# A change to a kernel

A Trainium2 kernel in raw Bass. Each change is traced through the code before it is run; then its result is given, and at the end why.

## The inputs

From the reference program:

~~~python
kernel_name = 'mk_xattn_ffn_d4_seqx_r8_6013e8'
~~~

The reference program's inputs, by name, type and shape:

~~~text
x: float32 [8, 256, 128]
ctx_768: float32 [8, 256, 96]
mask_1x1xSxS2_bk0: bool [1, 1, 256, 256]
mask_BxS2_bf1: bool [8, 256]
L0_xattn_ln_gamma: float32 [128]
L0_xattn_ln_beta: float32 [128]
L0_xattn_Wq: float32 [128, 1024]
L0_xattn_Wkv: float32 [96, 2048]
L0_xattn_Wo: float32 [1024, 128]
L0_xattn_bo: float32 [128]
L0_ffn_gate_w: float32 [128, 8]
L0_ffn_ew1: float32 [8, 128, 256]
L0_ffn_ew2: float32 [8, 128, 256]
L0_ffn_ew3: float32 [8, 256, 128]
L0_ffn_sw1: float32 [128, 256]
L0_ffn_sw2: float32 [128, 256]
L0_ffn_sw3: float32 [256, 128]
L1_xattn_Wq: float32 [128, 128]
L1_xattn_Wk: float32 [128, 96]
L1_xattn_Wv: float32 [128, 96]
L1_xattn_Wo: float32 [128, 128]
L1_ffn_switch_w: float32 [128, 8]
L1_ffn_switch_b: float32 [8]
L1_ffn_w1: float32 [8, 128, 512]
L1_ffn_b1: float32 [8, 512]
L1_ffn_w2: float32 [8, 512, 128]
L1_ffn_b2: float32 [8, 128]
L2_xattn_Wq: float32 [128, 128]
L2_xattn_bq: float32 [128]
L2_xattn_Wk: float32 [96, 128]
L2_xattn_bk: float32 [128]
L2_xattn_Wv: float32 [96, 128]
L2_xattn_bv: float32 [128]
L2_ffn_gate_w: float32 [8, 128]
L2_ffn_w1: float32 [8, 352, 128]
L2_ffn_w3: float32 [8, 352, 128]
L2_ffn_w2: float32 [8, 128, 352]
L3_xattn_g_norm: float32 [128]
L3_xattn_null_kv: float32 [2, 64]
L3_xattn_Wq: float32 [128, 1024]
L3_xattn_Wkv: float32 [96, 2048]
L3_xattn_Wout: float32 [1024, 128]
L3_xattn_g_out: float32 [128]
L3_ffn_W_fc: float32 [512, 128]
L3_ffn_b_fc: float32 [512]
L3_ffn_A_fc: float32 [16, 128]
L3_ffn_B_fc: float32 [512, 16]
L3_ffn_W_proj: float32 [128, 512]
L3_ffn_b_proj: float32 [128]
L3_ffn_A_proj: float32 [16, 512]
L3_ffn_B_proj: float32 [128, 16]
~~~

## The kernel

This version passes the check below. Parts that the changes do not touch are left out, as marked.

~~~python
from contextlib import ExitStack
import numpy as np
import concourse.bass as bass
from concourse import mybir
F32 = mybir.dt.float32
BF16 = mybir.dt.bfloat16
F16 = mybir.dt.float16
U32 = mybir.dt.uint32
U8 = mybir.dt.uint8
ALU = mybir.AluOpType
ACT = mybir.ActivationFunctionType
AX = mybir.AxisListType
RMAX = bass.bass_isa.ReduceOp.max
P = 128
B, S, D = 8, 256, 128
T = B * S
NT = T // P
DC = 96
# ... lines 19 to 26 left out
        self.n, self.nh, self.dh, self.scale = n, nh, dh, scale
        self.pieces, self.mask, self.null = pieces, mask, null
class FeedForward:
    def __init__(self, n, E, routed, FT, last, gated, k):
        self.n, self.E, self.routed, self.FT, self.last, self.gated, self.k = n, E, routed, FT, last, gated, k
        self.U = (8 if n == 1 else E) * FT
class Counted:
    def __init__(self, sem, base):
        self.sem, self.base = sem, base
class Ring:
    def __init__(self, filled, act, dve):
        self.filled, self.act, self.dve = filled, act, dve
class AttentionSems:
    def __init__(self, c):
        self.ring = Ring(c["filled"], c["act"], c["dve"])
        self.scores, self.negmax, self.exp, self.turn = c["scores"], c["negmax"], c["exp"], c["turn"]
        self.pt = [c["pt0"], c["pt1"]]
        self.av, self.norm, self.stats, self.yn = c["av"], c["norm"], c["stats"], c["yn"]
        self.vhigh, self.vlow = c["vhigh"], c["vlow"]
        self.ctxb, self.qm, self.ostats, self.onorm = c["ctxb"], c["qm"], c["ostats"], c["onorm"]
# ... lines 47 to 49 left out
        self.stats, self.yn, self.lnf, self.lne = c["stats"], c["yn"], c["lnf"], c["lne"]
# ... lines 51 to 58 left out
FFN = [
    FeedForward(n=0, E=9, routed=8, FT=2, last=128, gated=True, k=2),
    FeedForward(n=1, E=9, routed=8, FT=4, last=128, gated=False, k=1),
# ... lines 62 to 105 stand in the diff
        if i < A.nh:
            st += [("scores", i), ("softmax", i)]
# ... lines 108 to 114 left out
def kind_steps(A, kinds):
    if kinds == "single":
        return single_schedule(A)
# ... lines 118 to 126 stand in the diff
        st.append(("gate", 0))
# ... lines 128 to 142 left out
def build(nc, a, out):
    ctx = ExitStack()
    with ctx:
        def sb(name, shape, dt=F32):
            return ctx.enter_context(nc.sbuf_tensor(name, shape, dt))
# ... lines 148 to 151 left out
        xnT = sb("xnT", [P, T])
        ctxT = sb("ctxT", [DC, T])
# ... lines 154 to 162 left out
        headmask = sb("headmask", [P, 16])
# ... lines 164 to 181 left out
        pen = sb("pen", [P, 2])
# ... lines 183 to 191 stand in the diff
        Pm = sb("Pm", [P, 2, 512])
        PTs = sb("PTs", [P, 4, 512])
        PTf = PTs[:, :, :].rearrange("p u s -> p (u s)")
        PTh = PTf[:, 0:1024].bitcast(F16).rearrange("p (u s) -> p u s", s=512)
        PTl = PTf[:, 1024:2048].bitcast(F16).rearrange("p (u s) -> p u s", s=512)
# ... lines 197 to 203 stand in the diff
        sn16 = sb("sn16", [16, S])
# ... lines 205 to 207 left out
        xnew = sb("xnew", [P, 4, D])
# ... lines 209 to 213 left out
        yn = sb("yn", [P, 4, D])
# ... lines 215 to 287 left out
        dve_chain = sem("dve_chain")
        out_written = sem("out_written")
        def ring(tag):
# ... lines 291 to 303 left out
        def counted(names, tag, layers):
# ... lines 305 to 307 left out
            for counts in layers:
                out.append({n: Counted(sems[n], total[n]) for n in names})
# ... lines 310 to 312 left out
        def att_counts(A):
            nh, nb = (A.nh, 1) if A.n == 2 else (A.nh * B, B)
            kinds = ["single"] if A.n == 2 else ["prologue", "first"] + ["mid"] * (B - 2) + ["last", "epilogue"]
            fills = sum(s[0] in FILLS for k in kinds for s in kind_steps(A, k))
# ... lines 317 to 323 stand in the diff
            return dict(h=F.U * NCH, silu=F.U * NCH if F.gated else 0, g=F.U * NCH, y=F.E * NCH, acc=F.E * NCH,
                        stats=NCH, yn=NCH if F.n < 3 else 0, lnf=NCH if F.n < 3 else 0,
# ... lines 326 to 328 left out
        def need(eng, s, value):
            if not isinstance(value, int) or value > 0:
                if isinstance(s, Counted):
                    eng.wait_ge(s.sem, s.base + value)
                else:
                    eng.wait_ge(s, value)
        def plain(eng):
            eng.sem_inc(waits_met[eng.engine], 1)
# ... lines 337 to 343 left out
        def ring_base(A, b, kinds):
            per = BATCH_FILLS[A.n]
            n0 = sum(s[0] in FILLS for s in att_prologue(A))
# ... lines 347 to 367 stand in the diff
        def v_of(A, kinds, parity):
# ... lines 369 to 371 left out
        def v_done(A, b, kinds, m, parity):
            before = 0 if kinds == "prologue" else len(v_of(A, "prologue", parity))
# ... lines 374 to 376 left out
        def batches(eng, A, body):
# ... lines 378 to 381 left out
            body(0, "first")
# ... lines 383 to 389 stand in the diff
                body(c, False)
# ... lines 391 to 394 left out
                 counted(list(ffn_counts(FFN[0])), "ffn_", [ffn_counts(F) for F in FFN])]
# ... lines 396 to 407 stand in the diff
            return last
# ... lines 409 to 414 left out
        AWk = {0: L0Wkv[:, 0:1024], 1: w1T[0:DC, 128:256], 2: w2a[0:DC, 128:256], 3: L3Wkv[:, 0:1024]}
# ... lines 416 to 423 stand in the diff
        PREP2 = [("n1", j) for j in range(6)] + [("n3", j) for j in range(6)] + [("n2", e) for e in range(8)]
# ... lines 425 to 453 left out
        def att_evac(A, move, kind, k, b, kinds, src):
            if kind == "q" and A.dh == 64:
                Q4 = Qz[:, :, :].rearrange("p (g u) s -> p g u s", u=2)
                v = src[:, :].rearrange("p (g s) -> p g s", s=S)
# ... lines 458 to 471 stand in the diff
            if kind == "v":
                return move(Vx2[:, 4 * k:4 * k + 4, 0:128], src[:, :].rearrange("p (t e) -> p t e", e=128))
            if kind == "sn":
# ... lines 475 to 489 stand in the diff
            return move(xnT[:, bass.ts(c, CH)], bank[6][:, :], gain)
        block = ctx.enter_context(nc.Block())
        @block.sync
        def _(sp):
# ... lines 494 to 548 left out
            sp.wait_ge(prep[2].filled, len(PREP2))
# ... lines 550 to 564 left out
        def _(pool):
# ... lines 566 to 572 left out
            link(pool.affine_select(out=ident[:, :], in_=ident[:, :], compare_op=ALU.not_equal, fill=1.0,
                                    base=0, pattern=[[-1, P]], channel_multiplier=1))
# ... lines 575 to 582 left out
            link(pool.affine_select(out=headmask[:, :], in_=headmask[:, :], compare_op=ALU.is_ge, fill=0.0,
                                    base=0, pattern=[[-8, 16]], channel_multiplier=1))
            link(pool.affine_select(out=headmask[:, :], in_=headmask[:, :], compare_op=ALU.is_ge, fill=0.0,
                                    base=7, pattern=[[8, 16]], channel_multiplier=-1))
            pool.memset(Qz[:, :, :], 0.0)
            pool.memset(On[:, :, 1024:1152], 0.0).then_inc(consts_ready, 1)
            count0 = [0]
            def normalise(n, stats_sem, value, yn_sem, scale, offset, turned, chain, at=0):
# ... lines 591 to 619 left out
            def attention(A):
# ... lines 621 to 623 left out
                if A.n == 3:
# ... lines 625 to 628 left out
                    pool.memset(On[:, :, 1024:1152], 0.0).then_inc(prep3_zero, 1)
                if A.n == 2:
                    pool.memset(Vx2[:, :, 128], 1.0).then_inc(zeroed, 1)
                if A.n == 3:
                    pool.wait_ge(prep3_rows, 1)
                    pool.partition_all_reduce(vmaxall[:, 3:4], vmax[:, 3:4], P, RMAX)
# ... lines 635 to 645 stand in the diff
                            need(pool, s.stats, h + 1)
                            pool.tensor_copy(x[:, 2 * h:2 * h + 2, :], xnew[:, 0:2, :])
# ... lines 648 to 680 stand in the diff
                        n[0] += 1
# ... lines 682 to 684 left out
                def own_norm(b, kinds):
                    chain = chain_at(b, kinds, 0)
                    need(pool, s.ostats, b + 1)
                    plain(pool)
                    chain(pool.tensor_scalar(ve[:, 2:4], mvo[:, :, 1], 1.0, EPS, ALU.mult, ALU.add))
                    chain(pool.tensor_tensor(rstd[:, 2:4], ve[:, 2:4], neghalf[:, 0:2], ALU.pow))
                    plain(pool)
                    pool.tensor_scalar(on1[:, 0, :], osb[:, 0, :], mvo[:, 0, 0:1], rstd[:, 2:3],
                                       ALU.subtract, ALU.mult)
                    chain(pool.tensor_scalar(on1[:, 1, :], osb[:, 1, :], mvo[:, 1, 0:1], rstd[:, 3:4],
                                             ALU.subtract, ALU.mult))
                    pool.tensor_tensor(on2[:, 0, :], on1[:, 0, :], gout_bc[:, :], ALU.mult)
                    pool.tensor_tensor(on2[:, 1, :], on1[:, 1, :], gout_bc[:, :],
                                       ALU.mult).then_inc(s.onorm.sem, 1)
                def tail(b, kinds):
                    chain = chain_at(b, kinds, links - 2 if A.null else 0)
                    need(pool, s.stats, b + 1)
                    pool.tensor_copy(x[:, bass.ds(b * 2, 2), :], xnew[:, 0:2, :])
                    normalise(2, s.stats, b + 1, s.yn, 1.0, EPS, None, chain)
# ... lines 704 to 707 left out
            def feed_forward(F):
                s = ffn_s[F.n]
                start = count[0]
                def body(c, first):
                    if first is None:
                        return
                    n = [0]
                    def chain(ins):
                        n[0] += 1
                        ins.then_inc(pool_chain, 1)
                        pool.wait_ge(pool_chain, c * 2 + (start + n[0]))
                    need(pool, s.stats, c + 1)
                    pool.tensor_copy(x[:, bass.ds(c * 4, 4), :], xnew[:, :, :])
                    twice = F.n == 2
                    normalise(4, s.stats, c + 1, s.yn, 1.0 + EPS if twice else 1.0,
                              EPS * EPS if twice else EPS, None, chain)
# ... lines 724 to 733 left out
        def _(act):
            def move(dst, src, gain=None, bias=None):
                if bias is not None:
                    return act.activation(dst, src, ACT.Identity, bias=bias, scale=1.0 if gain is None else gain)
                if gain is None or isinstance(gain, float):
                    return act.activation(dst, src, ACT.Copy, scale=1.0 if gain is None else gain)
                return act.activation(dst, src, ACT.Identity, scale=gain)
            for n, (kind, k) in enumerate(SETUP):
                if n % 2 == 0:
                    act.wait_ge(setup.filled, n + 1)
                    setup_evac(move, kind, k, bank_of(n)).then_inc(setup.act, 1)
            boundary(act, "act", 1)
            def attention(A):
                s = att_s[A.n]
                if A.n in prep:
                    r = prep[A.n]
                    for n, (kind, k) in enumerate(PREP2 if A.n == 2 else PREP3):
                        if n % 2 == 0:
                            act.wait_ge(r.filled, n + 1)
# ... lines 753 to 755 left out
                def body(b, kinds):
                    nh = A.nh
                    for kind, k, m, base in steps(A, b, kinds):
                        if kind == "softmax":
                            need(act, s.negmax, b * nh + (k + 1))
                            need(act, s.turn, b * nh + (k - 1))
                            if A.null:
                                act.activation(pn[:, :, k], dn[:, k % 4, :], ACT.Exp)
                            for qt in range(2):
                                last = act.activation(Pm[:, k % 2, qt * S:(qt + 1) * S],
                                                      bank[k % 2][:, qt * S:(qt + 1) * S], ACT.Exp,
                                                      bias=negm[:, k % 4, qt:qt + 1])
                            last.then_inc(s.exp.sem, 1)
                        elif kind == "turn" and (A.n != 2 or k % 2 == 0):
                            need(act, s.turn, b * nh + (k + 1))
                            need(act, s.av, b * nh + (k - 3))
                            move((PTs if A.n == 2 else PTh)[:, k % 4, :],
                                 bank[2 + k % 2][:, :]).then_inc(s.pt[0].sem, 1)
                        elif kind == "v" and A.n != 2 and m % 2:
                            need(act, s.ring.filled, b * BATCH_FILLS[A.n] + (m + 1))
                            v_high(A, move, k, bank_of(m)).then_inc(s.vhigh.sem, 1)
                        elif kind == "v" and A.n != 2:
                            need(act, s.vlow, b * v_count(A, 0) + v_done(A, b, kinds, m, 0))
                            act.sem_inc(s.ring.act.sem, 1)
                        elif kind in FILLS and m % 2 == 0:
                            need(act, s.ring.filled, b * BATCH_FILLS.get(A.n, 0) + (m + 1))
                            att_evac(A, move, kind, k, b, kinds, bank_of(m)).then_inc(s.ring.act.sem, 1)
                batches(act, A, body)
            def feed_forward(F):
                s = ffn_s[F.n]
                def body(c, first):
# ... lines 787 to 829 left out
        def _(pe):
            def mm(o, l, r, start=True, stop=True):
                return pe.matmul(o, l, r, start=start, stop=stop)
            def turn(o, i):
                n = i.shape[0]
                return pe.transpose(o, i, ident[0:n, 0:n])
            pe.wait_ge(consts_ready, 2)
            for n, (kind, k) in enumerate(SETUP):
                ps = bank_of(n)
# ... lines 839 to 858 left out
                last.then_inc(setup.filled, 1)
# ... lines 860 to 893 left out
            def attention(A):
                s = att_s[A.n]
                Wq, Wk, Wv = AWq[A.n], AWk[A.n], AWv[A.n]
                if A.n in prep:
                    r = prep[A.n]
                    loaded(pe, "l2f" if A.n == 2 else "l3")
                    for n, (kind, k) in enumerate(PREP2 if A.n == 2 else PREP3):
                        if n >= 2:
                            pe.wait_ge(r.dve if n % 2 else r.act, n // 2)
                        prep_fill(kind, k, bank_of(n)).then_inc(r.filled, 1)
# ... lines 904 to 914 left out
                per = BATCH_FILLS.get(A.n, 0)
                def fills_read(b, m):
# ... lines 917 to 948 stand in the diff
                    elif kind == "sn":
                        plain(pe)
                        last = mm(ps[0:16, 0:S], Wn, xnT[:, bass.ts(bw, S)])
                    elif kind == "snt":
                        fills_read(b, m)
# ... lines 954 to 980 stand in the diff
                            last = turn(ps[:, t * P:(t + 1) * P], yn[:, at + t, :])
                    last.then_inc(s.ring.filled.sem, 1)
                def body(b, kinds):
# ... lines 984 to 993 stand in the diff
                                if A.mask == "full":
# ... lines 995 to 1001 stand in the diff
                            if A.n == 2:
# ... lines 1003 to 1009 left out
                            last.then_inc(s.turn.sem, 1)
                        elif kind == "av":
                            if A.n == 2:
                                need(pe, s.pt[k % 2], k // 2 + 1)
                                need(pe, s.norm, k - 1)
                                for qt in range(2):
                                    for kt in range(2):
                                        last = mm(bank[4 + k % 2][:, qt * S:qt * S + 129],
                                                  PTs[:, k % 4, kt * S + qt * P:kt * S + (qt + 1) * P],
                                                  Vx2[:, 2 * k + kt, :], kt == 0, kt == 1)
# ... lines 1020 to 1027 stand in the diff
                                    r = (k % 2) * 2 + qt
                                    for kt in range(2):
# ... lines 1030 to 1036 stand in the diff
                            fill(kind, k, b, kinds, m, bank_of(m))
                batches(pe, A, body)
            def feed_forward(F):
# ... lines 1040 to 1062 left out
                def ln(c):
# ... lines 1064 to 1067 left out
                def body(c, first):
# ... lines 1069 to 1074 left out
                    for kind, k in ffn_schedule(F, first):
                        if kind == "gate" and k == 0:
                            need(pe, s.lne, 0 if first else c - 1)
                            plain(pe)
                            mm(bank[6][0:8, :], gw, xc).then_inc(s.gt.sem, 1)
# ... lines 1080 to 1135 left out
        def _(dve):
# ... lines 1137 to 1141 left out
            def move(dst, src, gain=None, bias=None):
                if gain is None and bias is None:
                    return dve.tensor_copy(dst, src)
                if bias is None:
                    return dve.tensor_scalar(dst, src, gain, None, ALU.mult)
                if gain is None:
                    return dve.tensor_scalar(dst, src, bias, None, ALU.add)
                return dve.tensor_scalar(dst, src, gain, bias, ALU.mult, ALU.add)
# ... lines 1150 to 1164 left out
            for n, (kind, k) in enumerate(SETUP):
# ... lines 1166 to 1168 left out
                if n % 2:
                    dve.wait_ge(setup.filled, n + 1)
# ... lines 1171 to 1191 left out
            dve.tensor_scalar(bqs[:, :], vecT[:, V_BQ:V_BQ + 1], ATT[2].scale, None,
                              ALU.mult).then_inc(consts_ready_dve, 1)
# ... lines 1194 to 1196 left out
            def prep3_operands():
# ... lines 1198 to 1204 left out
                dve.tensor_copy(NVflat[64:128, 1:128:18],
                                nv_col[64:128, 0:1].to_broadcast([64, 8])).then_inc(prep3_done, 1)
# ... lines 1207 to 1214 left out
                for i, w in enumerate((fcn, prn)):
                    link(dve.tensor_scalar(w, w, rqs[:, i:i + 1], ROUND, ALU.mult, ALU.add))
                    link(dve.tensor_scalar(w, w, -ROUND, 127.0, ALU.add, ALU.min))
                    dve.tensor_scalar(w, w, -128.0, qsc[:, i:i + 1], ALU.max, ALU.mult).then_inc(prep3_done, 1)
            def attention(A):
# ... lines 1220 to 1222 left out
                if A.n in prep:
                    r = prep[A.n]
                    for n, (kind, k) in enumerate(PREP2 if A.n == 2 else PREP3):
                        if n % 2:
# ... lines 1227 to 1239 stand in the diff
                    n = [0]
                    def chain(ins):
# ... lines 1242 to 1245 left out
                        dve.wait_ge(dve_chain, b * per_links + (first_off(kinds) + n[0]))
                    for kind, k, m, base in steps(A, b, kinds):
                        if kind == "softmax":
                            need(dve, s.scores, b * nh + (k + 1))
# ... lines 1250 to 1255 stand in the diff
                                                  ALU.subtract).then_inc(s.negmax.sem, 1)
# ... lines 1257 to 1262 left out
                        elif kind == "v" and A.n != 2 and m % 2:
                            need(dve, s.vhigh, b * v_count(A, 1) + v_done(A, b, kinds, m, 1))
                            v_low(A, dve, k, bank_of(m)).then_inc(s.ring.dve.sem, 1)
# ... lines 1266 to 1273 left out
                        elif kind == "norm" and A.n == 2:
# ... lines 1275 to 1282 left out
                            last.then_inc(s.norm.sem, 1)
                            need(dve, s.norm, k + 1)
                            chain(dve.tensor_tensor(xnew[:, 0:2, :], rtmp[:, 0:2, :], x[:, 2 * k:2 * k + 2, :],
# ... lines 1286 to 1293 stand in the diff
                                pnv = pn[:, :, 2 * p:2 * p + 2].rearrange("p q h -> p h q")
# ... lines 1295 to 1304 left out
                            dve.tensor_tensor(dst.rearrange("p q (h e) -> p h q e", h=2), o[:, :, :, 0:A.dh],
# ... lines 1306 to 1315 stand in the diff
                                stats(osb, 2, chain, s.ostats.sem, mvo)
                            else:
                                if A.n == 0:
                                    dve.tensor_tensor(rtmp[:, 0:2, :], ps, bopen[:, :, :],
# ... lines 1320 to 1339 stand in the diff
                used = {}
                def first_off(kinds):
                    if kinds == "prologue":
                        return start
# ... lines 1344 to 1350 stand in the diff
                    count[0] = start + used["prologue"] + used["first"] + (B - 2) * used["mid"] + used["last"] + used["epilogue"]
            def feed_forward(F):
                s = ffn_s[F.n]
                per_links = {0: 11, 1: 8, 2: 11, 3: 0}[F.n]
                start = count[0]
                used = []
                def body(c, first):
# ... lines 1358 to 1360 left out
                    def chain(ins):
                        n[0] += 1
                        ins.then_inc(dve_chain, 1)
                        dve.wait_ge(dve_chain, c * per_links + (start + n[0]))
                    for kind, k in ffn_schedule(F, first):
# ... lines 1366 to 1396 left out
                        elif kind == "gate" and k == 2:
                            need(dve, s.gx, c + 1)
                            if F.k == 1:
                                chain(dve.tensor_reduce(gs[:, :], ge[:, :, :], AX.X, ALU.add))
                                chain(dve.reciprocal(gr[:, :], gs[:, :]))
                                dve.tensor_tensor(wpad[:, :, 0:8], oh0[:, :, :],
                                                  gr[:, :].unsqueeze(2).to_broadcast([P, 4, 8]),
                                                  ALU.mult).then_inc(s.w.sem, 1)
# ... lines 1405 to 1417 left out
                        elif kind == "up" and F.gated:
# ... lines 1419 to 1423 left out
                            dve.tensor_tensor(G[0:M, u % (2 * F.FT), :], sg[0:M, u % 2, :],
                                              bank[2 + u % 2][0:M, :], ALU.mult).then_inc(s.g.sem, 1)
# ... lines 1426 to 1445 left out
                        elif kind == "fin":
                            need(dve, s.acc, c * F.E + F.E)
                            if F.n == 3:
                                dve.tensor_tensor(x[:, bass.ds(c * 4, 4), :], acc[:, :, :],
                                                  x[:, bass.ds(c * 4, 4), :], ALU.add).then_inc(s.stats.sem, 1)
# ... lines 1451 to 1478 left out
~~~

## The check

Each version is built for the chip and then run in the instruction-level simulator with its race detector on. The run must end, and the outputs must be finite and agree with the reference within bounds. A version can fail by a data race, a semaphore race, a deadlock, NaN or inf, wrong values, a read of memory that it has not written, or a refusal by the build. The simulator fills memory that was never written with NaN and refuses most reads of bytes that still belong to an earlier tile. The race detector takes semaphore waits and drains, with what follows from them, as order. Queue order serves between TensorE's matmuls and transposes, except in the row-tile case below; on another engine it does not order a compute instruction's write after an earlier compute instruction's read, whatever the distance. It also counts as data races, when nothing orders them, two engines on one PSUM bank and 32-partition quadrant, reads included; two matmuls from different row tiles of one tiling mode into one bank and quadrant; and two Pool instructions in which different Q7 cores both read or both write the same 16 partitions, the cores being counted from each operand's start partition. A wait on an engine's compute instruction covers its earlier compute instructions. Most reads of SBUF or PSUM bytes last written under another tensor's name are refused, padding included.

## Change 1, to the kernel above

~~~diff
--- before.py
+++ after.py
@@ -62,44 +62,51 @@
     FeedForward(n=2, E=8, routed=8, FT=3, last=96, gated=True, k=2),
     FeedForward(n=3, E=1, routed=0, FT=4, last=128, gated=False, k=0),
 ]
-BATCH_FILLS = {0: 18, 1: 6, 3: 22}
+BATCH_FILLS = {0: 18, 1: 4, 3: 22}
+WIDE = {0: [("q", 3)], 1: [("k", 3)], 3: [("v", 1)], 4: [("v", 3)], 5: [("outT", -1)],
+        6: [("wo", 0), ("resid", 0), ("q", 0)], 7: [("k", 0)], 8: [("outT", 0)], 9: [("q", 1)],
+        10: [("k", 1)], 11: [("v", 0)], 12: [("v", 2), ("outT", 1), ("ln", 0)], 13: [("q", 2)],
+        14: [("k", 2)], 15: [("outT", 2)]}
+WIDE_NULL = {0: [("q", 3)], 1: [("k", 3)], 3: [("v", 1)], 4: [("v", 3), ("outT", -1)],
+             5: [("outN", 0), ("turns", 0)], 6: [("wo", 0), ("resid", 0), ("q", 0)], 7: [("k", 0)], 8: [("outT", 0)],
+             9: [("q", 1)], 10: [("k", 1)], 11: [("v", 0), ("resid2", 0)], 12: [("v", 2), ("outT", 1)],
+             13: [("q", 2), ("sn", 0)], 14: [("k", 2)],
+             15: [("ln", 0), ("outT", 2), ("snt", 0)]}
+NARROW = {4: [("outT", -1)], 6: [("wo", 0), ("resid", 0)], 12: [("ln", 0), ("turns", 0)]}
+PREVIOUS = [("outT", -1), ("outN", 0), ("wo", 0), ("resid", 0), ("resid2", 0), ("ln", 0)]
+OWN = [("q", 3), ("k", 3), ("v", 1), ("v", 3)]
+def head_steps(i):
+    st = [("scores", i), ("softmax", i)] if i < 16 else []
+    st += [("turn", i - 1)] if i < 17 else []
+    st += [("low", i - 2)] if i < 18 else []
+    st.append(("av", i - 3))
+    if (i - 3) % 2:
+        st.append(("norm", (i - 3) // 2))
+    return st
 def att_schedule(A, first, last):
+    table = WIDE_NULL if A.null else WIDE if A.pieces >= 8 else NARROW
     st = []
     for i in range(A.nh):
-        st += [("scores", i), ("softmax", i)]
-        if i >= 1:
-            st.append(("turn", i - 1))
-        if i >= 2:
-            st.append(("low", i - 2))
-        if i >= 3:
-            st.append(("av", i - 3))
-            if (i - 3) % 2:
-                st.append(("norm", (i - 3) // 2))
-        if i == 4 and not first and A.null:
-            st.append(("resid2", 0))
-        if i == 7 and not first:
-            st.append(("ln", 0))
-        if A.pieces >= 8 and i in (8, 12):
-            st.append(("outT", i // 4 - 2))
-    wide = A.pieces >= 8
-    q = [] if last else [("q", j) for j in range(4 if wide else 1)]
-    k = [] if last else [("k", j) for j in range(4 if wide else 1)]
-    v = [] if last else [("v", j) for j in range(4 if wide else 1)]
-    sn = [] if last or not A.null else [("sn", 0), ("snt", 0)]
-    st += [("low", 14), ("av", 13), ("norm", 6)] + q[:2] + [("turn", 15)] + q[2:] + [("low", 15)]
-    if wide:
-        st.append(("outT", 2))
-    st += [("av", 14)] + k[:2] + [("av", 15), ("norm", 7)] + k[2:] + sn
-    st += [("outT", 3), ("outT", 4)] if A.null else [("outT", 3 if wide else 0)]
-    if A.null:
-        return st + [("wo", 0), ("resid", 0), ("wo", 1)] + v
-    return st + (v[:1] or [("wo", 1)]) + [("wo", 0), ("resid", 0)] + v[1:]
+        st += [(kind, k) for kind, k in head_steps(i) if k >= 0 or not first]
+        for step in table.get(i, []):
+            if step in PREVIOUS:
+                if not first:
+                    st.append(step)
+            elif step in OWN or step[0] in ("outT", "turns") or not last:
+                st.append(step)
+    return st
 def att_prologue(A):
-    wide = A.pieces >= 8
-    n = 4 if wide else 1
-    st = [("q", j) for j in range(n)] + [("k", j) for j in range(n)]
-    st += [("sn", 0), ("snt", 0)] if A.null else []
-    return st + [("v", j) for j in range(n)]
+    if A.n == 1:
+        return [(kind, j) for kind in "qkv" for j in range(4)] + [("turns", 0)]
+    st = [(kind, j) for j in range(3) for kind in "qk"]
+    return st + ([("sn", 0), ("snt", 0), ("v", 0), ("v", 2)] if A.null else [("v", 0), ("v", 2), ("turns", 0)])
+def att_epilogue(A):
+    st = []
+    for i in range(16, 19):
+        st += [(kind, k - 16 if kind != "norm" else k - 8) for kind, k in head_steps(i)]
+    st.append(("outT", -1))
+    return st + ([("outN", 0), ("turns", 0)] if A.null else []) + PREVIOUS[2:4] + (
+        [("resid2", 0)] if A.null else []) + [("ln", 0)]
 def single_schedule(A):
     st = [("q", j) for j in range(4)] + [("k", j) for j in range(4)] + [("v", j) for j in range(4)]
     for i in range(A.nh + 4):
@@ -118,9 +125,9 @@
     if kinds == "prologue":
         return att_prologue(A)
     if kinds == "epilogue":
-        return ([("resid2", 0)] if A.null else []) + [("ln", 0)]
+        return att_epilogue(A)
     return att_schedule(A, kinds == "first", kinds == "last")
-FILLS = ("q", "k", "v", "sn", "snt", "outT", "wo", "ln")
+FILLS = ("q", "k", "v", "sn", "snt", "outT", "outN", "wo", "ln", "turns")
 def ffn_schedule(F, first):
     st = []
     if F.k:
@@ -183,9 +190,9 @@
         neghalf = sb("neghalf", [P, 4])
         Qz = sb("Qz", [P, 16, S])
         kT = sb("kT", [P, 8, S])
-        VxF = sb("VxF", [P, 2208])
-        VxH = VxF[:, 0:1104].bitcast(F16)
-        VxL = VxF[:, 1104:2208].bitcast(F16)
+        VxF = sb("VxF", [P, 2304])
+        VxH = VxF[:, 0:1152].bitcast(F16)
+        VxL = VxF[:, 1152:2304].bitcast(F16)
         vscale = sb("vscale", [P, 4])
         vmax = sb("vmax", [P, 4])
         vmaxall = sb("vmaxall", [P, 4])
@@ -197,7 +204,6 @@
         On = sb("On", [P, 2, 9 * P])
         OT = sb("OT", [P, 9, S])
         ctxb = sb("ctxb", [DC, S])
-        QTs = sb("QTs", [P, S])
         negm = sb("negm", [P, 4, 2])
         rden = sb("rden", [P, 2, 2, 2])
         den = sb("den", [P, 2, 2, 2])
@@ -317,7 +323,7 @@
             vfills = [m % 2 for k in kinds if A.n != 2 for kind, j, m, _ in steps(A, 0, k) if kind == "v"]
             return dict(vhigh=sum(vfills), vlow=len(vfills) - sum(vfills), filled=fills, act=(fills + 1) // 2, dve=fills // 2, scores=nh, negmax=nh, exp=nh,
                         turn=nh, pt0=nh // 2 if A.n == 2 else nh, pt1=nh // 2 if A.n == 2 else nh, av=nh, norm=nh if A.n == 2 else nh // 2, stats=B,
-                        yn=B, ctxb=0 if A.n == 2 else B, qm=nh if A.n == 1 else 0,
+                        yn=B, ctxb=B if A.dh == 64 else 0, qm=4 * B if A.n == 1 else 0,
                         ostats=B if A.null else 0, onorm=B if A.null else 0)
         def ffn_counts(F):
             routed = NCH if F.k else 0
@@ -347,21 +353,20 @@
             if kinds == "first":
                 return n0
             f0 = sum(s[0] in FILLS for s in att_schedule(A, True, False))
-            assert f0 + 1 == per, (A.n, f0)
             return n0 + f0 - per
         def steps(A, b, kinds):
             st = kind_steps(A, kinds)
             if kinds in ("single", "prologue"):
                 base = 0
             elif kinds == "epilogue":
-                base = ring_base(A, b, "last") + sum(s[0] in FILLS for s in kind_steps(A, "last"))
+                base = ring_base(A, b, "last") + sum(s[0] in FILLS for s in kind_steps(A, "last")) - BATCH_FILLS[A.n]
             else:
                 base = ring_base(A, b, kinds)
                 if kinds == "mid":
                     assert sum(s[0] in FILLS for s in st) == BATCH_FILLS[A.n], (A.n, st)
             n = base
             for kind, k in st:
-                if kind == "wo" and k == 0:
+                if kind in ("wo", "snt"):
                     assert n % 2 == 1, (A.n, kinds, n)
                 yield kind, k, n, base
                 n += kind in FILLS
@@ -383,7 +388,7 @@
             with eng.Fori(1, B - 1) as b:
                 body(b, "mid")
             body(B - 1, "last")
-            body(B - 1, "epilogue")
+            body(B, "epilogue")
         def chunks(eng, F, body):
             body(0, True)
             with eng.Fori(1, NCH) as c:
@@ -396,12 +401,17 @@
         Vx2 = VxF[:, 0:16 * 129].rearrange("p (t e) -> p t e", e=129)
         def Vheads(A, kt, part):
             e = A.dh + 1
-            return part[:, kt * 1104:kt * 1104 + 16 * e].rearrange("p (h e) -> p h e", e=e)
+            at = 1152 if A.dh == 64 else 16 * e
+            return part[:, kt * at:kt * at + 16 * e].rearrange("p (h e) -> p h e", e=e)
+        def Vhead(A, b, kt, h, part):
+            if A.dh == 64:
+                return Vheads(A, kt, part)[:, h, :]
+            return part[:, bass.ds(b * 288 + (kt * 144 + 9 * h), 9)]
         def v_parts(A, k, src):
             if A.dh == 64:
                 return [((k // 2, slice(8 * (k % 2), 8 * (k % 2) + 8)), src[:, :].rearrange("p (h e) -> p h e", e=64))]
-            return [((kt, slice(0, 16)), src[:, kt * 128:kt * 128 + 128].rearrange("p (h e) -> p h e", e=8))
-                    for kt in range(2)]
+            return [((4 * k + t, slice(0, 16)), src[:, t * 128:t * 128 + 128].rearrange("p (h e) -> p h e", e=8))
+                    for t in range(4)]
         def v_high(A, move, k, src):
             for (kt, hs), v in v_parts(A, k, src):
                 last = move(Vheads(A, kt, VxH)[:, hs, 0:A.dh], v, vscale[:, A.n:A.n + 1])
@@ -416,8 +426,9 @@
         AWv = {0: L0Wkv[:, 1024:2048], 1: w1T[0:DC, 256:384], 2: w2a[0:DC, 256:384],
                3: L3Wkv[:, 1024:2048]}
         AWo = {0: L0Wo, 1: w1T[:, 384:512].rearrange("p (c d) -> p c d", d=D), 3: L3Wo}
-        def keys_of(A, h):
-            return kT[:, h // 2, :] if A.dh == 64 else kT[:, 0, :] if A.n == 1 else kT[:, h, :]
+        kTall = kT[:, :, :].rearrange("p h s -> p (h s)")
+        def keys_of(A, b, h):
+            return kT[:, h // 2, :] if A.dh == 64 else kTall[:, bass.ts(b, S)] if A.n == 1 else kT[:, h, :]
         def bank_of(n):
             return bank[6 + n % 2]
         SETUP = [("ctx", j) for j in range(4)] + [("vec", 0), ("l1w", 0)] + [("ln", j) for j in range(4)]
@@ -458,14 +469,12 @@
                 move(Q4[0:64, 2 * k:2 * k + 2, 0, :], v[0:64], A.scale)
                 return move(Q4[64:128, 2 * k:2 * k + 2, 1, :], v[64:128], A.scale)
             if kind == "q" and A.n == 1:
-                return move(QTs[:, :], src[:, 0:S], A.scale)
+                return move(xnT[:, k * 512:(k + 1) * 512], src[:, :], A.scale)
             if kind == "q":
                 return move(Qz[:, 2 * k:2 * k + 2, :].rearrange("p h s -> p (h s)"), src[:, :], A.scale,
                             bqs[:, 0:1])
-            if kind == "k" and A.dh == 64:
+            if kind == "k" and A.n != 2:
                 return move(kT[:, 2 * k:2 * k + 2, :].rearrange("p h s -> p (h s)"), src[:, :])
-            if kind == "k" and A.n == 1:
-                return move(kT[:, 0, :], src[:, 0:S])
             if kind == "k":
                 return move(kT[:, 2 * k:2 * k + 2, :].rearrange("p h s -> p (h s)"), src[:, :], None,
                             vecT[:, V_BK:V_BK + 1])
@@ -475,15 +484,15 @@
                 return move(sn16[:, :], src[0:16, 0:S], -A.scale)
             if kind == "snt":
                 return move(nsn[:, :, :].rearrange("p q h -> p (q h)"), src[:, 0:32])
-            if kind == "outT" and A.dh == 64 and k < 4:
-                return move(OT[:, 2 * k:2 * k + 2, :].rearrange("p c s -> p (c s)"), src[:, :])
-            if kind == "outT":
+            if kind == "outT" and A.dh == 64:
+                g = k % 4
+                return move(OT[:, 2 * g:2 * g + 2, :].rearrange("p c s -> p (c s)"), src[:, :])
+            if kind in ("outT", "outN"):
                 return move(OT[:, 8 if A.null else 0, :], src[:, 0:S])
-            if kind == "wo":
-                assert k == 1
+            if kind == "turns":
                 return move(scrap[:, :], src[:, 0:1])
             assert kind == "ln"
-            bl = k if A.n == 2 else b if kinds == "epilogue" else b - 1
+            bl = k if A.n == 2 else b - 1
             return move(xnT[:, bass.ts(bl, S)], src[:, 0:S])
         def ffn_ln_evac(F, move, c):
             gain = vecT[:, V_GNORM:V_GNORM + 1] if F.n == 2 else None
@@ -635,11 +644,13 @@
                     pool.partition_all_reduce(amx, am, P, RMAX).then_inc(prep3_max, 1)
                 start = count[0]
                 a_, c_ = (1.0 + EPS, EPS * EPS) if A.n == 3 and False else (1.0, EPS)
-                def masks(bw):
-                    plain(pool)
-                    for h in range(16):
-                        pool.tensor_scalar(Qz[:, h, :], QTs[:, :], headmask[:, h:h + 1], None,
-                                           ALU.mult).then_inc(s.qm.sem, 1)
+                def masks(b, bw):
+                    for h in range(0, 16, 4):
+                        if b is not None:
+                            need(pool, s.scores, b * 16 + (h + 4))
+                        pool.tensor_tensor(
+                            Qz[:, h:h + 4, :], xnT[:, bass.ts(bw, S)].unsqueeze(1).to_broadcast([P, 4, S]),
+                            headmask[:, h:h + 4].unsqueeze(2).to_broadcast([P, 4, S]), ALU.mult).then_inc(s.qm.sem, 1)
                 def body(b, kinds):
                     if A.n == 2:
                         for h in range(A.nh):
@@ -648,33 +659,27 @@
                             need(pool, s.ring.filled, 12 + h - 1)
                             normalise(2, s.stats, h + 1, s.yn, 1.0, EPS, None, link, 2 * (h % 2))
                         return
+                    if A.n == 1 and kinds == "prologue":
+                        need(pool, s.ring.act, 1)
+                        masks(None, 0)
+                        return
                     if kinds == "prologue":
                         pool.tensor_copy(ctxb[:, :], ctxT[:, 0:S]).then_inc(s.ctxb.sem, 1)
-                        if A.n == 1:
-                            need(pool, s.ring.act, 1)
-                            masks(0)
                         return
-                    if kinds == "epilogue":
+                    if A.n != 1 and kinds in ("first", "mid"):
+                        m = [m for kind, k, m, _ in steps(A, b, kinds) if (kind, k) == ("v", 3)][0]
+                        need(pool, s.ring.filled, b * BATCH_FILLS[A.n] + (m + 1))
+                        pool.tensor_copy(ctxb[:, :], ctxT[:, bass.ts(b + 1, S)]).then_inc(s.ctxb.sem, 1)
+                    if A.n == 1 and kinds == "first":
+                        need(pool, s.ring.act, 2)
+                        need(pool, s.ring.dve, 2)
+                        masks(0, 1)
+                    if A.n == 1 and kinds == "mid":
+                        masks(b, b + 1)
+                    if kinds != "first":
                         if A.null:
-                            tail(b, kinds)
-                        return
-                    at = {n: (k, m, base) for n, (k, m, base) in (
-                        (kind, (k, m, base)) for kind, k, m, base in steps(A, b, kinds))}
-                    base = at["scores"][2]
-                    if kinds != "last":
-                        need(pool, s.ring.filled, b * BATCH_FILLS[A.n] + base if A.n != 2 else base)
-                        pool.tensor_copy(ctxb[:, :], ctxT[:, bass.ts(b + 1, S)]).then_inc(s.ctxb.sem, 1)
-                    if A.null:
-                        if kinds != "first":
-                            tail(b - 1, kinds)
-                        own_norm(b, kinds)
-                        return
-                    if A.n == 1 and kinds != "last":
-                        m = [m for kind, k, m, _ in steps(A, b, kinds) if kind == "q"][0]
-                        reader = s.ring.dve if m % 2 else s.ring.act
-                        need(pool, reader, b * (BATCH_FILLS[1] // 2) + m // 2 + 1)
-                        masks(b + 1)
-                    tail(b, kinds)
+                            own_norm(b - 1, kinds)
+                        tail(b - 1, kinds)
                 def chain_at(b, kinds, off):
                     n = [0]
                     def chain(ins):
@@ -917,32 +922,24 @@
                     need(pe, s.ring.act, b * (per // 2) + (m + 1) // 2)
                     need(pe, s.ring.dve, b * (per // 2) + m // 2)
                 def fill(kind, k, b, kinds, m, ps):
-                    bw = 0 if kinds in ("prologue", "single") else b + 1
+                    bw = 0 if kinds in ("prologue", "single") else b if (kind, k) in OWN else b + 1
                     need(pe, s.ring.dve if m % 2 else s.ring.act, b * (per // 2) + m // 2)
                     if kind == "q" and A.dh == 64:
                         for g in range(2):
                             hp = 2 * k + g
                             last = mm(ps[:, g * S:(g + 1) * S], Wq[:, hp * P:(hp + 1) * P], xnT[:, bass.ts(bw, S)])
-                    elif kind == "q" and A.n == 1:
-                        last = mm(ps[:, 0:S], Wq, xnT[:, bass.ts(bw, S)])
                     elif kind == "q":
                         last = mm(ps[:, :], Wq, xnT[:, k * 512:(k + 1) * 512])
                     elif kind == "k" and A.dh == 64:
                         for g in range(2):
                             hp = 2 * k + g
                             last = mm(ps[:, g * S:(g + 1) * S], Wk[:, hp * P:(hp + 1) * P], ctxT[:, bass.ts(bw, S)])
-                    elif kind == "k" and A.n == 1:
-                        last = mm(ps[:, 0:S], Wk, ctxT[:, bass.ts(bw, S)])
                     elif kind == "k":
                         last = mm(ps[:, :], Wk, ctxT[:, k * 512:(k + 1) * 512])
                     elif kind == "v" and A.dh == 64:
                         need(pe, s.ctxb, bw + 1)
                         last = mm(ps[:, :], ctxb[:, (k // 2) * P:(k // 2 + 1) * P],
                                   Wv[:, (k % 2) * 512:(k % 2 + 1) * 512])
-                    elif kind == "v" and A.n == 1:
-                        need(pe, s.ctxb, bw + 1)
-                        for kt in range(2):
-                            last = mm(ps[:, kt * P:(kt + 1) * P], ctxb[:, kt * P:(kt + 1) * P], Wv)
                     elif kind == "v":
                         for t in range(4):
                             last = mm(ps[:, t * P:(t + 1) * P], ctxT[:, (4 * k + t) * P:(4 * k + t + 1) * P], Wv)
@@ -954,27 +951,27 @@
                         plain(pe)
                         for qt in range(2):
                             last = turn(ps[:, qt * 16:(qt + 1) * 16], sn16[:, qt * P:(qt + 1) * P])
-                    elif kind == "outT" and A.dh == 64 and k < 4:
+                    elif kind == "outT" and A.dh == 64:
                         need(pe, s.norm, b * 8 + (2 * k + 2))
                         for c in range(2):
                             for qt in range(2):
-                                last = turn(ps[:, c * S + qt * P:c * S + (qt + 1) * P],
-                                            On[:, qt, (2 * k + c) * P:(2 * k + c + 1) * P])
-                    elif kind == "outT":
-                        need(pe, s.norm, b * 8 + 8)
+                                at = (2 * (k % 4) + c) * P
+                                last = turn(ps[:, c * S + qt * P:c * S + (qt + 1) * P], On[:, qt, at:at + P])
+                    elif kind in ("outT", "outN"):
+                        need(pe, s.norm, b * 8)
                         c = 8 if A.null else 0
                         for qt in range(2):
                             last = turn(ps[:, qt * P:(qt + 1) * P], On[:, qt, c * P:(c + 1) * P])
-                    elif kind == "wo" and k == 0:
+                    elif kind == "wo":
                         fills_read(b, m)
                         for qt in range(2):
                             for c in range(A.pieces):
                                 last = mm(ps[:, qt * P:(qt + 1) * P], OT[:, c, qt * P:(qt + 1) * P],
                                           AWo[A.n][:, c, :], c == 0, c == A.pieces - 1)
-                    elif kind == "wo":
+                    elif kind == "turns":
                         last = turn(ps[:, 0:P], ident[:, :])
                     else:
-                        bl = (k if A.n == 2 else b if kinds == "epilogue" else b - 1)
+                        bl = k if A.n == 2 else b - 1
                         need(pe, s.yn, bl + 1)
                         at = 2 * (k % 2) if A.n == 2 else 0
                         for t in range(2):
@@ -984,10 +981,10 @@
                     nh = A.nh
                     for kind, k, m, base in steps(A, b, kinds):
                         if kind == "scores":
-                            if k == 0:
-                                fills_read(b, m if A.n == 2 else base - 1 if A.n == 1 else base - 2)
-                            if A.n == 1:
-                                need(pe, s.qm, b * nh + (k + 1))
+                            if k == 0 and kinds in ("single", "first"):
+                                fills_read(b, m)
+                            if A.n == 1 and k % 4 == 0:
+                                need(pe, s.qm, b * 4 + (k // 4 + 1))
                             need(pe, s.exp, b * nh + (k - 1))
                             for qt in range(2):
                                 o = bank[k % 2][:, qt * S:(qt + 1) * S]
@@ -995,7 +992,7 @@
                                     mm(o, identb[:, :], mb0[:, qt, :], True, False)
                                 elif A.mask == "key":
                                     mm(o, onesb[:, :], mb3[:, bass.ts(b, S)], True, False)
-                                last = mm(o, Qz[:, k, qt * P:(qt + 1) * P], keys_of(A, k), A.mask is None, True)
+                                last = mm(o, Qz[:, k, qt * P:(qt + 1) * P], keys_of(A, b, k), A.mask is None, True)
                             last.then_inc(s.scores.sem, 1)
                         elif kind == "turn":
                             need(pe, s.exp, b * nh + (k + 1))
@@ -1020,8 +1017,6 @@
                             else:
                                 need(pe, s.pt[1], b * nh + (k + 1))
                                 p = k // 2
-                                if k == 0:
-                                    fills_read(b, base)
                                 if k % 2 == 0:
                                     need(pe, s.norm, b * 8 + (p - 1))
                                 for qt in range(2):
@@ -1030,7 +1025,7 @@
                                         for n, (pp, vv) in enumerate(((PTh, VxH), (PTh, VxL), (PTl, VxH))):
                                             last = mm(bank[4 + p % 2][:, r * P:r * P + A.dh + 1],
                                                       pp[:, k % 4, kt * S + qt * P:kt * S + (qt + 1) * P],
-                                                      Vheads(A, kt, vv)[:, k, :], kt == 0 and n == 0,
+                                                      Vhead(A, b if k >= 0 else b - 1, kt, k % 16, vv), kt == 0 and n == 0,
                                                       kt == 1 and n == 2)
                             last.then_inc(s.av.sem, 1)
                         elif kind in FILLS:
@@ -1227,13 +1222,13 @@
                             dve.wait_ge(r.filled, n + 1)
                             prep_evac(move, kind, k, bank_of(n)).then_inc(r.dve, 1)
                 if A.n != 2:
-                    for kt in range(2):
+                    for kt in range(2 if A.dh == 64 else 2 * B):
                         one = vscale[:, A.n:A.n + 1].to_broadcast([P, 16])
                         link(dve.tensor_copy(Vheads(A, kt, VxH)[:, :, A.dh], one))
                         last = dve.tensor_tensor(Vheads(A, kt, VxL)[:, :, A.dh], one,
                                                  Vheads(A, kt, VxH)[:, :, A.dh], ALU.subtract)
                     last.then_inc(ones_set, 1)
-                per_links = {0: 13, 1: 10, 2: 0, 3: 53}[A.n]
+                per_links = {0: 12, 1: 9, 2: 0, 3: 53}[A.n]
                 start = count[0]
                 nh = A.nh
                 def body(b, kinds):
@@ -1250,6 +1245,8 @@
                             v = bank[k % 2][:, :].rearrange("p (q s) -> p q s", s=S)
                             nm = negm[:, k % 4, :]
                             if A.null:
+                                if k == 0:
+                                    need(dve, s.ring.dve, b * (BATCH_FILLS[A.n] // 2) + m // 2)
                                 chain(dve.tensor_reduce(nm, v, AX.X, ALU.max, negate=True))
                                 chain(dve.tensor_tensor(nm, nm, nsn[:, :, k], ALU.min))
                                 dve.tensor_tensor(dn[:, k % 4, :], nm, nsn[:, :, k],
@@ -1286,8 +1283,8 @@
                                                     ALU.add))
                             stats(xnew, 2, chain, s.stats.sem)
                         elif kind == "norm":
-                            p = k
-                            need(dve, s.av, b * nh + (2 * p + 2))
+                            p = k % 8
+                            need(dve, s.av, b * nh + (2 * k + 2))
                             o = bank[4 + p % 2][:, :].rearrange("p (h q e) -> p h q e", h=2, q=2)
                             rd = rden[:, p % 2, :, :]
                             if A.null:
@@ -1306,10 +1303,10 @@
                                               rd.unsqueeze(3).to_broadcast([P, 2, 2, A.dh]),
                                               ALU.mult).then_inc(s.norm.sem, 1)
                         elif kind == "resid":
-                            mw = m - 1
+                            mw, bl = m - 1, b - 1
                             need(dve, s.ring.filled, b * BATCH_FILLS[A.n] + (mw + 1))
                             ps = bank_of(mw)[:, 0:S].rearrange("p (t d) -> p t d", d=D)
-                            need(dve, s.yn if not A.null else s.onorm, b)
+                            need(dve, s.yn if not A.null else s.onorm, b - 1)
                             if A.null:
                                 dve.tensor_copy(osb[:, :, :], ps).then_inc(s.ring.dve.sem, 1)
                                 need(dve, s.ring.dve, b * (BATCH_FILLS[A.n] // 2) + mw // 2 + 1)
@@ -1320,20 +1317,20 @@
                                                       ALU.add).then_inc(s.ring.dve.sem, 1)
                                     need(dve, s.ring.dve, b * (BATCH_FILLS[A.n] // 2) + mw // 2 + 1)
                                     chain(dve.tensor_tensor(xnew[:, 0:2, :], rtmp[:, 0:2, :],
-                                                            x[:, bass.ds(b * 2, 2), :], ALU.add))
+                                                            x[:, bass.ds(bl * 2, 2), :], ALU.add))
                                 else:
-                                    dve.tensor_tensor(xnew[:, 0:2, :], ps, x[:, bass.ds(b * 2, 2), :],
+                                    dve.tensor_tensor(xnew[:, 0:2, :], ps, x[:, bass.ds(bl * 2, 2), :],
                                                       ALU.add).then_inc(s.ring.dve.sem, 1)
                                     need(dve, s.ring.dve, b * (BATCH_FILLS[A.n] // 2) + mw // 2 + 1)
                                 stats(xnew, 2, chain, s.stats.sem)
                         elif kind == "resid2":
-                            bl = b if kinds == "epilogue" else b - 1
+                            bl = b - 1
                             need(dve, s.onorm, bl + 1)
                             need(dve, s.yn, bl)
                             chain(dve.tensor_tensor(xnew[:, 0:2, :], on2[:, :, :], x[:, bass.ds(bl * 2, 2), :],
                                                     ALU.add))
                             stats(xnew, 2, chain, s.stats.sem)
-                        elif kind in FILLS and m % 2 and not (kind == "wo" and k == 0):
+                        elif kind in FILLS and m % 2 and kind != "wo":
                             need(dve, s.ring.filled, b * BATCH_FILLS.get(A.n, 0) + (m + 1))
                             att_evac(A, move, kind, k, b, kinds, bank_of(m)).then_inc(s.ring.dve.sem, 1)
                     used[kinds] = n[0]
@@ -1344,7 +1341,7 @@
                     if kinds == "first":
                         return start + used["prologue"]
                     before = used["prologue"] + used["first"] - per_links
-                    return start + before + (used["last"] if kinds == "epilogue" else 0)
+                    return start + before + (used["last"] - per_links if kinds == "epilogue" else 0)
                 batches(dve, A, body)
                 if A.n != 2:
                     assert used["mid"] == per_links, (A.n, used, per_links)
~~~

### Trace

1. The hunks, in order.
   - `BATCH_FILLS[1]` goes 6 to 4. Tables WIDE, WIDE_NULL and NARROW replace the hand-placed steps, and `head_steps` carries the tails of heads 13 to 15 into the next batch with negative k.
   - The prologue and epilogue are rewritten, FILLS gains outN and turns, and VxF grows from 2208 to 2304 while QTs goes.
   - The `qm` total becomes 4*B, and ctxb counts only for dh 64.
   - Ring bases change, `wo`/`snt` get a parity assert, and the epilogue runs with b = B.
   - V and K views hold all batches for layer 1, and layer 1's q is evacuated into xnT.
   - Pool `masks` becomes four 4-head instructions with `scores` waits, and the Pool body is reordered.
   - PE fills, the scores waits, av indices, DVE norm/resid/resid2 indices and `per_links` change.

2. Ring numbers, layer 1.
   - Prologue: 12 + turns = 13 fills. First: turns only, so 1. Mid: outT, wo, ln, turns = 4, matching the constant.
   - Mid base is 13+1-4 = 10, giving outT 10, wo 11 (odd), ln 12, turns 13.
   - Epilogue base is 10+4-4 = 10, wo 11.
   - The parity assert holds.

3. Ring numbers, layer 0.
   - Prologue is 9, first is 15 and mid is 18. The mid base is 6: q3 6, k3 7, v1 8, v3 9, outT-1 10, wo 11.
   - Last has 10, so the epilogue base is -2 and wo is -1, and `-1 % 2 == 1`.

4. Ring numbers, layer 3.
   - Prologue is 10 with snt at 7. First is 18 with snt at 27. Mid is 22 at base 6, with wo 13 and snt 27.
   - The epilogue base is 6+12-22 = -4, wo -1.
   - All asserts pass.

5. Negative heads: does `turn` with k = -1 read the right slot? `Pm[:, k % 2]` gives 1 and `k % 4` gives 3, the slots of head 15. `need(pe, s.exp, b * nh + (k + 1))` is b*16, which is all of the previous batch. norm k = -2 waits for av b*16-2 and uses p = 6. In "first" the filter `k >= 0 or not first` drops them. The epilogue subtracts 16 and 8 and runs at b = 8, so the totals agree.

6. The `fills_read` before scores 0 is gone for mid batches. Who covers q0 and k0 of layer 0? They are fills 12 and 13, and each later fill waits for the evacuation two before it. Fill 15 therefore already waits for 13, and fill 14 for 12. q3 (6) and k3 (7) are covered by fills 8 and 9 at i = 3 and 4, well before scores 12. Closed by `need(pe, s.ring.dve if m % 2 else s.ring.act, ...)`.

7. nsn in layer 3: the snt evacuation (DVE) overwrites what softmax 15 reads. In "first", k2 (25) is DVE's last odd fill before snt and precedes softmax 15. `fills_read(b, 27)` also asks for act up to 26, which is outT 2. ACT issues that after its softmax 15, which waited for negmax 16. The order is complete. The read side in the next batch is closed by the new `need(dve, s.ring.dve, ...)` with m//2 = 3, covering fill 5.

8. V storage. Layer 1 needs 16 tiles of 144 fp16, which is 2304 fp16 or 1152 fp32 words per part, exactly the new half. `b * 288 + (kt * 144 + 9 * h)` addresses tile 2b+kt. For dh 64, 1152 + 1040 = 2192 fits. ctxb is rewritten after v3 is filled, and v0 waits for `bw + 1`. No overlap.

9. Layer 1's Q in xnT: fill k reads its 512 columns before the evacuation writes them. `masks(None, 0)` waits for act 1 (q0), and `masks(0, 1)` waits for act 2 and dve 2, covering fills 0 to 3. `qm` gets 4 per call over 8 calls = 32 = 4*B. PE waits for b*4 + k//4 + 1. Counts agree.

10. Order inside the Pool body of layer 1, mid batch:
    - `masks(b, b + 1)` comes first, with `need(pool, s.scores, b * 16 + (h + 4))` for h = 0, 4, 8, 12.
    - Only after it comes `tail(b - 1, kinds)`, whose `normalise(2, s.stats, b + 1, s.yn, ...)` raises yn.

    At b = 1 the waits are scores 20, 24, 28 and 32, and then tail(0) raises yn to 1. "first" runs no tail, so yn is 0 until then.

11. PE in the same batch: NARROW places `12: [("ln", 0), ("turns", 0)]`, emitted after `head_steps(12)` and before `head_steps(13)`. The ln fill has bl = 0 and issues `need(pe, s.yn, bl + 1)`, so yn must reach 1. By then PE has issued scores for heads 0 to 12 of batch 1, so scores stand at 16 + 13 = 29. Can PE pass? It needs Pool's tail(0).

12. Can Pool pass? With scores at 29 it completes the masks for h = 0, 4 and 8 (20, 24, 28) and stops at 32. Scores 30 to 32 come from heads 13 to 15, behind PE's ln wait in program order. No other line printed raises `s.yn` for this layer or `s.scores`. The cycle is closed: PE waits for yn 1, Pool waits for scores 32. The parent ran ln at i = 7 but had no scores wait in its masks.

13. Is the same knot in layers 0 and 3? There Pool waits only for v3 filled (i = 4) before the tail. The layer 3 own_norm waits for ostats from resid at i = 6, and resid2 and ln come at 11 and 15. They move on. DVE `per_links` 12 and 9 are held by an assert whose chain lines are partly left out, as are the lines of `v_done`.

14. Weighing. Parity, slot wrap, V layout and the nsn reuse close on printed lines. The layer 1 cycle is met on every schedule at batch 1, since both waits sit in fixed program order. The forecast is that the run stops with PE on yn and Pool on scores.

Verdict before the run: it deadlocks (chance of passing: 3 in 100).

### Result

The version failed with a data race.

~~~text
RaceCondition: Single-core race (core 0)
WRITE(On) without proper synchronization with prior op READ(On) which is PE instruction #3863, but this WRITE is only synchronized with PE instructions through #3862.
Prior Instruction I-5720 :  PE Matmult wait:S[att_norm]>=R[PE_tmp_5717] out=[dt.float32@bank6_set:[[512, 128], [1, 128]]] in=[dt.float32@ident_set:[[128, 128], [1, 128]], dt.float32@On_set:[[2304, 128], [1, 128]]] start_tensor_calc=True stop_tensor_calc=True is_transpose=True tile_size=(128, 128) tile_position=(0, 0) 
Current Instruction I-11045 : DVE TensorTensor wait:S[dve_chain]>=R[DVE_tmp_11042] out=[dt.float32@On_set:[[2304, 128], [8, 2], [1152, 2], [1, 8]]] in=[dt.float32@bank4_set:[[512, 128], [128, 4], [1, 8]], dt.float32@rden_set:[[8, 128], [1, 4], [0, 8]]] op=AluOpType.mult  update:S[att_norm]++1
~~~

## Trying a fix

`[8, 2]` on `On` means layer 1. DVE's write is `norm` 0 of a mid batch; PE #3863 is `outT` -1 reading the previous batch from the same columns. In `head_steps(4)`, `av` 1 precedes `norm` 0, but `NARROW[4]` adds `outT` only afterwards: the `av` wait covers #3862, not the next instruction. That entry set it off. The read belongs after `norm` -1 at i = 2 and before `av` 1: i = 3. Then the existing `av` wait covers it. `WIDE_NULL[5]` likely repeats this through `outN`'s shared columns; moving `v` 3, `outT`, `outN` together preserves ring numbers. Layer 0 reads pieces 6 and 7, safe from `norm` 0. Steps 10 to 12's deadlock lies later in the batch; `tail` must precede `masks`.

~~~diff
--- before.py
+++ after.py
@@ -68,10 +68,10 @@
         10: [("k", 1)], 11: [("v", 0)], 12: [("v", 2), ("outT", 1), ("ln", 0)], 13: [("q", 2)],
         14: [("k", 2)], 15: [("outT", 2)]}
-WIDE_NULL = {0: [("q", 3)], 1: [("k", 3)], 3: [("v", 1)], 4: [("v", 3), ("outT", -1)],
-             5: [("outN", 0), ("turns", 0)], 6: [("wo", 0), ("resid", 0), ("q", 0)], 7: [("k", 0)], 8: [("outT", 0)],
+WIDE_NULL = {0: [("q", 3)], 1: [("k", 3)], 3: [("v", 1), ("v", 3), ("outT", -1), ("outN", 0)],
+             5: [("turns", 0)], 6: [("wo", 0), ("resid", 0), ("q", 0)], 7: [("k", 0)], 8: [("outT", 0)],
              9: [("q", 1)], 10: [("k", 1)], 11: [("v", 0), ("resid2", 0)], 12: [("v", 2), ("outT", 1)],
              13: [("q", 2), ("sn", 0)], 14: [("k", 2)],
              15: [("ln", 0), ("outT", 2), ("snt", 0)]}
-NARROW = {4: [("outT", -1)], 6: [("wo", 0), ("resid", 0)], 12: [("ln", 0), ("turns", 0)]}
+NARROW = {3: [("outT", -1)], 6: [("wo", 0), ("resid", 0)], 12: [("ln", 0), ("turns", 0)]}
 PREVIOUS = [("outT", -1), ("outN", 0), ("wo", 0), ("resid", 0), ("resid2", 0), ("ln", 0)]
 OWN = [("q", 3), ("k", 3), ("v", 1), ("v", 3)]
@@ -675,10 +675,10 @@
                         need(pool, s.ring.dve, 2)
                         masks(0, 1)
-                    if A.n == 1 and kinds == "mid":
-                        masks(b, b + 1)
                     if kinds != "first":
                         if A.null:
                             own_norm(b - 1, kinds)
                         tail(b - 1, kinds)
+                    if A.n == 1 and kinds == "mid":
+                        masks(b, b + 1)
                 def chain_at(b, kinds, off):
                     n = [0]
~~~

`norm` 0 now waits for an `av` issued after each moved read. The order of fills is unchanged, so ring numbers, parities and chain totals stay. `v` 3 still follows the last `av` of the previous batch. `tail` needs only `resid` at i = 6, so `yn` arrives before `ln` at i = 12, and the masks still precede the next batch's scores. The remaining risk is a later fault in layer 3, which the run likely had not reached. Chance of passing: 74 in 100.

The patched version passed the check.

The run confirms the patch as a whole: it cures the race and ends without the deadlock; it was not run on a chip. No run tested the `masks` hunk or the layer 3 hunk alone, and the latter guesses at left-out `norm` lines. Given up: PE asks for the last `norm` one head sooner, four layer 3 fills crowd i = 3, and `masks` can no longer start before `tail`. No other place needs mending on the printed lines.

## Why change 1 failed

A wait on an engine's compute instruction covers that instruction and its earlier compute instructions (the check's rule), so of PE's reads a wait on `av` protects only those that PE issued up to it; matmuls complete in program order (the Trainium skill's TensorE page). In the parent the last `outT` stood at the end of its own batch, ahead of the next batch's av 0 and av 1.

A chip can be harmed: the code lets DVE replace values before PE reads them, which would give a mixed batch.

The trace in hindsight. Step 5 missed the place. It followed head -1 through `Pm` and the av and norm counts, but never asked who still reads `On` when norm 0 of the next batch runs. Listing the steps of i = 4, `head_steps(4)` and then `NARROW[4]`, as av 1, norm 0, then outT would have shown the overlap.

Step 6 did not visit the removed av lines `if k == 0:` and `fills_read(b, base)`. Keeping them would not have cured this race: they wait only for fills numbered below `base`, and in a mid batch of layer 1 the moved outT is fill `base` itself.

Steps 10 to 12 hold: scores reach 29 and Pool wants 32 before `tail(0)` raises yn. No run reported this second fault, which follows from the printed lines if the left-out body of `normalise` raises yn, as its call suggests. The patched version removes it by putting `tail` before `masks`: `tail` waits for stats from `resid` at i = 6, ahead of the ln at i = 12. Step 14 ranked the deadlock first, yet the racing read sits at i = 4.

To carry over. When a step that reads a single-buffered tensor is moved into the next batch's schedule, find each new write of the bytes that it reads and check that a wait ahead of the write covers the moved read itself or something ordered after it. Do the same for each wait removed with the old placement.
